# A change to a kernel

A Trainium2 kernel in Tile for eight cores. Each change is traced through the code before it is run; then its result is given, and at the end why.

## The inputs

From the reference program:

~~~python
kernel_name = 'mk_conv_seq_d2_conv_nchw512_r4_beae93'
~~~

The reference program's inputs, by name, type and shape, before any split over the cores:

~~~text
x: bfloat16 [16, 128, 32, 32]
L0_conv_norm_w: bfloat16 [128]
L0_conv_norm_b: bfloat16 [128]
L0_conv_qkv_w: bfloat16 [384, 128]
L0_conv_qkv_b: bfloat16 [384]
L0_conv_proj_w: bfloat16 [128, 128]
L0_conv_proj_b: bfloat16 [128]
L1_conv_norm1_w: bfloat16 [1, 128, 1, 1]
L1_conv_conv_w: bfloat16 [128, 128]
L1_conv_conv_b: bfloat16 [128]
L1_conv_norm2_w: bfloat16 [1, 128, 1, 1]
L1_conv_ffn_w1: bfloat16 [512, 128]
L1_conv_ffn_b1: bfloat16 [512]
L1_conv_ffn_w2: bfloat16 [128, 512]
L1_conv_ffn_b2: bfloat16 [128]
~~~

## The kernel

This version passes the check below.

~~~python
import concourse.bass as bass
import concourse.tile as tile
from concourse import mybir
from concourse.libnrt import (
    PhysicalAddress,
    get_dma_mask_from_physical,
    logical_to_physical_core_id,
)
F32 = mybir.dt.float32
BF16 = mybir.dt.bfloat16
I32 = mybir.dt.int32
ACTF = mybir.ActivationFunctionType
ALU = mybir.AluOpType
ET = mybir.EngineType
C = 128
L = 1024
NIMG = 2
BLOCKS = [(0, 0, 512), (0, 512, 512), (1, 0, 512), (1, 512, 256), (1, 768, 256)]
NB = len(BLOCKS)
LAG = 2
UG = 3
TAIL = [3, 2, 0, 4, 2, 3, 4, 2, 4, 3, 4, 2, 3, 1, 4, 0, 3, 4, 4, 2, 3, 1, 4, 2, 3, 4, 4, 3, 4]
WARM = (4, 12)
SAFE = 82944.0
def input_shard_spec():
    return {"x": (("core_a", "core_b", "hbm"), None, None, None)}
def kernel(tc, ins, outs):
    nc = tc.nc
    ins = {k: v[tuple(slice(None) for _ in v.shape)] for k, v in ins.items()}
    out = outs[0][:, :, :, :]
    out_v = out.rearrange("(r i) c h w -> i c r (h w)", i=NIMG)
    x_v = ins["x"].rearrange("i c h w -> i c (h w)")
    from contextlib import ExitStack
    with ExitStack() as es:
        cst = es.enter_context(tc.tile_pool(name="cst", bufs=1))
        stg = es.enter_context(tc.tile_pool(name="stg", bufs=1))
        ppool = es.enter_context(tc.tile_pool(name="pp", bufs=6))
        wk = es.enter_context(tc.tile_pool(name="wk", bufs=2))
        wl = es.enter_context(tc.tile_pool(name="wl", bufs=1))
        fb = es.enter_context(tc.tile_pool(name="fb", bufs=2))
        ps_s = es.enter_context(
            tc.tile_pool(name="ps_s", bufs=2, space=bass.MemoryType.PSUM)
        )
        ps_m = es.enter_context(
            tc.tile_pool(name="ps_m", bufs=2, space=bass.MemoryType.PSUM)
        )
        def misc(shape=(C, 512), dt=F32):
            return ps_m.tile(list(shape), dt, name="misc", tag="m")
        def stile():
            return ps_s.tile([C, UG * 512], F32, name="sps", tag="s")
        recv = [stg.tile([C, 8, w], BF16, name=f"recv{b}") for b, (_, _, w) in enumerate(BLOCKS)]
        ysb = [stg.tile([C, w], BF16, name=f"ysb{b}") for b, (_, _, w) in enumerate(BLOCKS)]
        cc = es.enter_context(
            tc.collective(
                replica_groups=[list(range(8))],
                shared_outs=[r[:] for r in recv],
                sems=NB,
            )
        )
        ms = tc.manual_schedule(engines={ET.PE, ET.Activation, ET.DVE, ET.Pool})
        es.enter_context(ms)
        xs = [cst.tile([C, L], BF16, name=f"x{i}") for i in range(NIMG)]
        nc.sync.dma_start(out=xs[0][:, 0:512], in_=x_v[0, :, 0:512])
        nc.scalar.dma_start(out=xs[0][:, 512:1024], in_=x_v[0, :, 512:1024])
        qw_nat = cst.tile([C, 3, C], BF16, name="qw_nat")
        nc.sync.dma_start(
            out=qw_nat[:], in_=ins["L0_conv_qkv_w"].rearrange("(t p) c -> p t c", p=C)
        )
        NV = 7
        vecs = cst.tile([NV, C], BF16, name="vecs")
        vec_srcs = [
            ins["L0_conv_norm_w"],
            ins["L0_conv_norm_b"],
            ins["L0_conv_proj_b"],
            ins["L1_conv_conv_b"],
            ins["L1_conv_ffn_b2"],
            ins["L1_conv_norm1_w"].rearrange("a c h w -> (a c h w)"),
            ins["L1_conv_norm2_w"].rearrange("a c h w -> (a c h w)"),
        ]
        qb_row = cst.tile([1, 3 * C], BF16, name="qb_row")
        b1_row = cst.tile([1, 4 * C], BF16, name="b1_row")
        nc.scalar.dma_start(out=vecs[0:1, :], in_=vec_srcs[0][None, :])
        nc.sync.dma_start(out=vecs[1:2, :], in_=vec_srcs[1][None, :])
        nc.scalar.dma_start(out=qb_row[:], in_=ins["L0_conv_qkv_b"][None, :])
        nc.scalar.preload_act_table_set("exp_and_others")
        nc.sync.dma_start(out=xs[1][:], in_=x_v[1])
        for i in range(2, 7):
            nc.sync.dma_start(out=vecs[i : i + 1, :], in_=vec_srcs[i][None, :])
        nc.sync.dma_start(out=b1_row[:], in_=ins["L1_conv_ffn_b1"][None, :])
        pw_nat = cst.tile([C, C], BF16, name="pw_nat")
        nc.sync.dma_start(out=pw_nat[:], in_=ins["L0_conv_proj_w"])
        cw_nat = cst.tile([C, C], BF16, name="cw_nat")
        nc.sync.dma_start(out=cw_nat[:], in_=ins["L1_conv_conv_w"])
        w1_nat = cst.tile([C, 4, C], BF16, name="w1_nat")
        nc.sync.dma_start(
            out=w1_nat[:], in_=ins["L1_conv_ffn_w1"].rearrange("(t p) c -> p t c", p=C)
        )
        w2_nat = cst.tile([C, 4 * C], BF16, name="w2_nat")
        nc.sync.dma_start(out=w2_nat[:], in_=ins["L1_conv_ffn_w2"])
        ident = cst.tile([C, C], BF16, name="ident")
        identf = cst.tile([C, C], F32, name="identf")
        nc.gpsimd.memset(identf[:], 0.0)
        nc.gpsimd.affine_select(
            out=identf[:], in_=identf[:], compare_op=ALU.not_equal, fill=1.0, base=0,
            pattern=[[-1, C]], channel_multiplier=1,
        )
        neg_half = cst.tile([C, 8], F32, name="neg_half")
        nc.gpsimd.memset(neg_half[:], -0.5)
        vT = [cst.tile([C, 8, 8, 32], BF16, name=f"vT{i}") for i in range(NIMG)]
        pw_pad = cst.tile([C, 8, 32], BF16, name="pw_pad")
        mneg = cst.tile([C, 4, 4, 32], BF16, name="mneg")
        nc.gpsimd.memset(vT[0][:, :, :, 16:32], 1.0)
        nc.gpsimd.memset(mneg[:], 0.0)
        nc.gpsimd.memset(pw_pad[:], 0.0)
        ones_b = cst.tile([C, C], BF16, name="ones_b")
        nc.vector.memset(ones_b[:], 1.0)
        junk = cst.tile([C, 512], BF16, name="junk")
        nc.vector.memset(junk[:], 0.0)
        ones_r = cst.tile([1, 512], BF16, name="ones_r")
        nc.vector.memset(ones_r[:], 1.0)
        mean_col = cst.tile([C, 1], BF16, name="mean_col")
        nc.vector.memset(mean_col[:], 1.0 / C)
        wqT = cst.tile([C, 8, 32], BF16, name="wqT")
        wkT = cst.tile([C, 8, 32], BF16, name="wkT")
        wvT = cst.tile([C, 8, 16], BF16, name="wvT")
        nc.vector.memset(wqT[:], 0.0)
        nc.vector.memset(wkT[:], 0.0)
        brow = cst.tile([1, 3, 8, 32], BF16, name="brow")
        nc.vector.memset(brow[:], 0.0)
        nc.vector.memset(brow[:, 1, :, 16:17], 1.0)
        nc.vector.tensor_copy(ident[:], identf[:])
        gsum = cst.tile([C, 32], F32, name="gsum")
        nc.vector.tensor_reduce(
            out=gsum[:], in_=identf[:].rearrange("p (g k) -> p g k", k=4),
            axis=mybir.AxisListType.X, op=ALU.add,
        )
        gmat = cst.tile([C, 32, 4], F32, name="gmat")
        nc.vector.tensor_scalar(
            out=gmat[:], in0=gsum[:, :, None].to_broadcast([C, 32, 4]),
            scalar1=0.25, scalar2=None, op0=ALU.mult,
        )
        hid = [cst.tile([C, L], BF16, name=f"hid{i}") for i in range(NIMG)]
        qT = [[cst.tile([C, L], BF16, name=f"q{i}{g}") for g in range(2)] for i in range(NIMG)]
        kT = [[cst.tile([C, L], BF16, name=f"k{i}{g}") for g in range(2)] for i in range(NIMG)]
        vcol = cst.tile([C, NV], F32, name="vcol")
        bcol = cst.tile([C, 6], F32, name="bcol")
        bvb = cst.tile([C, 2], BF16, name="bvb")
        pbias = cst.tile([C, 1], F32, name="pbias")
        pwT = cst.tile([C, 2, C], BF16, name="pwT")
        cwT = cst.tile([C, C], BF16, name="cwT")
        w1T = cst.tile([C, 4 * C], BF16, name="w1T")
        w2T = cst.tile([C, 4, C], BF16, name="w2T")
        dsel = cst.tile([C, 4], BF16, name="dsel")
        hsel = cst.tile([C, 4], BF16, name="hsel")
        hselh = cst.tile([C, 4], F32, name="hselh")
        NW, NBB, PB, CB, B2, N1W, N2W = range(7)
        gnt = {}
        def gn_stats(i, h):
            if h == 0:
                gnt[i] = cst.tile([C, 2, 6], F32, name=f"bnst{i}")
            nc.vector.bn_stats(
                out=gnt[i][:, h, :], in_=xs[i][:, 512 * h : 512 * h + 512]
            )
        def gn_mm(i):
            st = gnt[i]
            mv = wk.tile([C, 2], F32, name="mv", tag="mv")
            nc.vector.bn_aggr(out=mv[:], in_=st[:].rearrange("p a b -> p (a b)"))
            st2 = wk.tile([C, 2], F32, name="st2", tag="st2")
            nc.vector.tensor_copy(st2[:, 0:1], mv[:, 0:1])
            nc.vector.scalar_tensor_tensor(
                out=st2[:, 1:2], in0=mv[:, 0:1], scalar=mv[:, 0:1], in1=mv[:, 1:2],
                op0=ALU.mult, op1=ALU.add,
            )
            gnt[i] = st2
        def gn_mm2(i):
            st2 = gnt[i]
            gps = misc((C, 2))
            nc.tensor.matmul(
                gps[:], lhsT=gmat[:].rearrange("p g k -> p (g k)"), rhs=st2[:],
                start=True, stop=True,
            )
            gm = wk.tile([C, 4], F32, name="gm", tag="gm")
            nc.vector.tensor_copy(gm[:, 0:2], gps[:])
            nc.vector.scalar_tensor_tensor(
                out=gm[:, 2:3], in0=gm[:, 0:1], scalar=gm[:, 0:1], in1=gm[:, 1:2],
                op0=ALU.mult, op1=ALU.subtract,
            )
            nc.vector.tensor_scalar(
                out=gm[:, 2:3], in0=gm[:, 2:3], scalar1=-1.0, scalar2=1e-5,
                op0=ALU.mult, op1=ALU.add,
            )
            rs = wk.tile([C, 3], F32, name="rs", tag="rs")
            nc.gpsimd.tensor_tensor(
                out=rs[:, 0:1], in0=gm[:, 2:3], in1=neg_half[:, 0:1], op=ALU.pow
            )
            gnt[i] = (gm, rs)
        def gn_scale(i):
            gm, rs = gnt[i]
            nc.vector.tensor_tensor(
                out=rs[:, 1:2], in0=rs[:, 0:1], in1=vcol[:, NW : NW + 1], op=ALU.mult
            )
            nc.vector.scalar_tensor_tensor(
                out=rs[:, 2:3], in0=gm[:, 0:1], scalar=rs[:, 1:2],
                in1=vcol[:, NBB : NBB + 1], op0=ALU.mult, op1=ALU.subtract,
            )
            for h in range(2):
                nc.vector.tensor_scalar(
                    out=hid[i][:, 512 * h : 512 * h + 512],
                    in0=xs[i][:, 512 * h : 512 * h + 512],
                    scalar1=rs[:, 1:2], scalar2=rs[:, 2:3],
                    op0=ALU.mult, op1=ALU.subtract,
                )
        def qk_mm(dst_ps, i, s, g, c0, n):
            w = (wqT, wkT)[s]
            nc.tensor.matmul(
                dst_ps,
                lhsT=w[:, 4 * g : 4 * g + 4, :].rearrange("c h k -> c (h k)"),
                rhs=hid[i][:, c0 : c0 + n],
                start=True, stop=True,
            )
        def qk_evac(src_ps, i, s, g, c0, n, act=False):
            dst = (qT, kT)[s][i][g][:, c0 : c0 + n]
            bias = bcol[:, 2 * s + g : 2 * s + g + 1]
            if act:
                nc.scalar.activation(out=dst, in_=src_ps, func=ACTF.Identity, bias=bias)
            else:
                nc.vector.tensor_scalar(
                    out=dst, in0=src_ps, scalar1=bias, scalar2=None, op0=ALU.add,
                )
        def warm_up(sp, cols):
            nc.tensor.matmul(
                sp[:, 0:cols], lhsT=ones_b[:], rhs=junk[:, 0:cols],
                start=True, stop=True,
            )
        wt = stile()
        for r in range(10):
            warm_up(wt, 256)
        gn_stats(0, 0)
        gn_stats(0, 1)
        gn_mm(0)
        gn_mm2(0)
        for r in range(WARM[0]):
            warm_up(wt, 128)
        tp = misc((C, 3, C), BF16)
        for t in range(3):
            nc.tensor.transpose(tp[:, t, :], qw_nat[:, t, :], ident[:])
        tpv = tp[:].rearrange("c t (a) -> c (t a)").rearrange("c (h k) -> c h k", k=48)
        sa = stile()
        vps = sa[:, 0:16].bitcast(BF16)
        nc.tensor.transpose(vps[:, 0:2], vecs[0:2, :], ident[0:2, 0:2])
        nc.vector.tensor_copy(vcol[:, 0:2], vps[:, 0:2])
        qbv = qb_row[:].rearrange("p (h k) -> p h k", k=48)
        for s in range(3):
            nc.vector.tensor_copy(brow[:, s, :, 0:16], qbv[:, :, 16 * s : 16 * s + 16])
        nc.vector.tensor_copy(wqT[:, :, 0:16], tpv[:, :, 0:16])
        nc.vector.tensor_copy(wkT[:, :, 0:16], tpv[:, :, 16:32])
        for s in range(3):
            for g in range(2):
                nc.tensor.matmul(
                    sa[:, 512 + 2 * s + g : 512 + 2 * s + g + 1],
                    lhsT=brow[:, s, 4 * g : 4 * g + 4, :].rearrange("p h k -> p (h k)"),
                    rhs=ones_b[0:1, 0:1],
                    start=True, stop=True,
                )
        for r in range(WARM[1]):
            warm_up(wt, 128)
        gn_scale(0)
        nc.vector.tensor_copy(bcol[:], sa[:, 512:518])
        sb = stile()
        qk_mm(sb[:, 0:512], 0, 0, 0, 0, 512)
        qk_mm(sb[:, 512:1024], 0, 1, 0, 0, 512)
        qk_evac(sb[:, 0:256], 0, 0, 0, 0, 256, act=True)
        qk_evac(sb[:, 256:512], 0, 0, 0, 256, 256)
        qk_evac(sb[:, 512:768], 0, 1, 0, 0, 256, act=True)
        qk_evac(sb[:, 768:1024], 0, 1, 0, 256, 256)
        nc.vector.tensor_copy(wvT[:], tpv[:, :, 32:48])
        nc.vector.tensor_reduce(
            out=hselh[:], in_=identf[:].rearrange("p (j k) -> p j k", k=32),
            axis=mybir.AxisListType.X, op=ALU.add,
        )
        nc.vector.tensor_copy(hsel[:], hselh[:])
        nc.vector.tensor_copy(
            dsel[:], identf[:].rearrange("p (j k) -> p j k", k=32)[:, :, 16]
        )
        def f_qk(i, s, g, h):
            ps = misc()
            qk_mm(ps[:], i, s, g, 512 * h, 512)
            qk_evac(ps[:], i, s, g, 512 * h, 512)
        def f_v(i, half):
            ps = misc()
            for t in range(4):
                nc.tensor.matmul(
                    ps[:, 128 * t : 128 * t + 128],
                    lhsT=hid[i][:, 128 * (4 * half + t) : 128 * (4 * half + t) + 128],
                    rhs=wvT[:].rearrange("c h k -> c (h k)"),
                    start=True, stop=True,
                )
            nc.vector.tensor_copy(
                vT[i][:, 4 * half : 4 * half + 4, :, 0:16],
                ps[:].rearrange("p (s h k) -> p s h k", s=4, h=8),
            )
        flag = [cst.tile([1, 1], I32, name=f"flag{i}") for i in range(NIMG + 1)]
        nmx = [cst.tile([C, 2, 2, 2], F32, name=f"nmx{i}") for i in range(NIMG)]
        sqt = {}
        def f_square(i, s, g, h):
            if (i, s, g) not in sqt:
                sqt[(i, s, g)] = wk.tile([C, L], BF16, name="sq", tag=f"sq{s}{g}", bufs=1)
            cols = slice(512 * h, 512 * h + 512)
            src = (qT, kT)[s][i][g]
            nc.vector.tensor_tensor(
                out=sqt[(i, s, g)][:, cols], in0=src[:, cols], in1=src[:, cols],
                op=ALU.mult,
            )
        def f_norm(i, parts):
            ps = misc((C, len(parts), 4, 4))
            for n_, (s, g, h) in enumerate(parts):
                for t in range(4):
                    c0 = 512 * h + 128 * t
                    nc.tensor.matmul(
                        ps[:, n_, t, :], lhsT=sqt[(i, s, g)][:, c0 : c0 + 128],
                        rhs=hsel[:], start=True, stop=True,
                    )
            for n_, (s, g, h) in enumerate(parts):
                nc.vector.tensor_reduce(
                    out=nmx[i][:, s, g, h : h + 1],
                    in_=ps[:, n_].rearrange("p t k -> p (t k)"),
                    axis=mybir.AxisListType.X, op=ALU.max,
                )
        def f_flag1(parts):
            mc = wk.tile([C, 2], BF16, name="mc", tag="mc")
            for s, ap in enumerate(parts):
                nc.vector.tensor_reduce(
                    out=mc[:, s : s + 1], in_=ap, axis=mybir.AxisListType.X, op=ALU.max
                )
            return mc
        def f_flag2(fl, mc):
            ps = misc((1, 2, C))
            for s in range(2):
                nc.tensor.matmul(
                    ps[:, s, :], lhsT=mc[:, s : s + 1], rhs=ident[:],
                    start=True, stop=True,
                )
            m2 = wk.tile([1, 4], F32, name="m2", tag="m2")
            nc.vector.tensor_reduce(
                out=m2[:, 0:2], in_=ps[:], axis=mybir.AxisListType.X, op=ALU.max,
            )
            nc.vector.tensor_tensor(
                out=m2[:, 2:3], in0=m2[:, 0:1], in1=m2[:, 1:2], op=ALU.mult
            )
            nc.vector.tensor_scalar(
                out=fl[:], in0=m2[:, 2:3], scalar1=SAFE, scalar2=None, op0=ALU.is_le,
            )
        def all_norms(i):
            return [nmx[i][:, s].rearrange("p g h -> p (g h)") for s in range(2)]
        def gen_pro0():
            f_v(0, 0)
            yield 0
            f_qk(0, 1, 0, 1)
            f_square(0, 0, 0, 0)
            f_square(0, 1, 0, 0)
            f_square(0, 1, 0, 1)
            yield 1
            f_qk(0, 0, 1, 0)
            yield 1
            f_qk(0, 1, 1, 0)
            yield 1
            f_norm(0, [(0, 0, 0), (1, 0, 0), (1, 0, 1)])
            mc = f_flag1([nmx[0][:, 0, 0, 0:1], nmx[0][:, 1, 0, :]])
            yield 1
            f_qk(0, 1, 1, 1)
            f_flag2(flag[2], mc)
            yield 1
            f_v(0, 1)
            f_square(0, 1, 1, 0)
            f_square(0, 1, 1, 1)
            yield 1
            f_qk(0, 0, 0, 1)
            yield 0
            f_qk(0, 0, 1, 1)
            yield 1
            f_norm(0, [(1, 1, 0), (1, 1, 1)])
            f_square(0, 0, 0, 1)
            f_square(0, 0, 1, 0)
            f_square(0, 0, 1, 1)
            yield 1
            f_norm(0, [(0, 0, 1), (0, 1, 0), (0, 1, 1)])
            mc = f_flag1(all_norms(0))
            yield 1
            f_flag2(flag[0], mc)
        def gen_w():
            vp = misc((C, 16), BF16)
            nc.tensor.transpose(vp[:, 0:NV], vecs[0:NV, :], ident[0:NV, 0:NV])
            nc.vector.tensor_copy(vcol[:, 2:NV], vp[:, 2:NV])
            nc.vector.tensor_copy(
                pw_pad[:, :, 0:16], pw_nat[:].rearrange("o (h k) -> o h k", k=16)
            )
            yield 1
            pp = misc((C, 2, C), BF16)
            for g in range(2):
                nc.tensor.transpose(
                    pp[:, g, :],
                    pw_pad[:, 4 * g : 4 * g + 4, :].rearrange("o h k -> o (h k)"),
                    ident[:],
                )
            nc.vector.tensor_copy(pwT[:], pp[:])
            nc.vector.tensor_copy(bvb[:], bcol[:, 4:6])
            yield 2
            pb = misc((C, 1))
            for g in range(2):
                nc.tensor.matmul(
                    pb[:], lhsT=pwT[:, g, :], rhs=bvb[:, g : g + 1],
                    start=(g == 0), stop=(g == 1),
                )
            nc.vector.tensor_tensor(
                out=pbias[:], in0=pb[:], in1=vcol[:, PB : PB + 1], op=ALU.add
            )
            yield 1
            cp = misc((C, C), BF16)
            nc.tensor.transpose(cp[:], cw_nat[:], ident[:])
            nc.vector.tensor_copy(cwT[:], cp[:])
            yield 1
            wp = misc((C, 4, C), BF16)
            for t in range(4):
                nc.tensor.transpose(wp[:, t, :], w1_nat[:, t, :], ident[:])
            nc.vector.tensor_scalar(
                out=w1T[:], in0=wp[:].rearrange("c t h -> c (t h)"),
                scalar1=vcol[:, N2W : N2W + 1], scalar2=None, op0=ALU.mult,
            )
            yield 1
            wp2 = misc((C, 4, C), BF16)
            for t in range(4):
                nc.tensor.transpose(wp2[:, t, :], w2_nat[:, C * t : C * t + C], ident[:])
            nc.vector.tensor_copy(w2T[:], wp2[:])
            yield 1
        def gen_img1():
            nc.gpsimd.memset(vT[1][:, :, :, 16:32], 1.0)
            gn_stats(1, 0)
            gn_stats(1, 1)
            yield 1
            gn_mm(1)
            yield 1
            gn_mm2(1)
            yield 2
            gn_scale(1)
            yield 2
            for g in range(2):
                for s in range(2):
                    for h in range(2):
                        f_qk(1, s, g, h)
                        yield 1
                        f_square(1, s, g, h)
                f_v(1, g)
                yield 2
                f_norm(1, [(0, g, 0), (0, g, 1)])
                yield 1
                f_norm(1, [(1, g, 0), (1, g, 1)])
                yield 1
            mc = f_flag1(all_norms(1))
            yield 1
            f_flag2(flag[1], mc)
        def put_max(i, parts):
            for g, hf in parts:
                mxs = fb.tile([C, 4, 4], F32, name="mxs", tag="mxs")
                for j in range(4):
                    rows = slice(32 * j, 32 * j + 32)
                    for tt in range(4):
                        t0 = 512 * hf + 128 * tt
                        sp = stile()
                        for h in range(2):
                            nc.tensor.matmul(
                                sp[:, 512 * h : 512 * h + 512],
                                lhsT=qT[i][g][rows, t0 : t0 + 128],
                                rhs=kT[i][g][rows, 512 * h : 512 * h + 512],
                                start=True, stop=True,
                            )
                        nc.vector.tensor_reduce(
                            out=mxs[:, tt, j : j + 1], in_=sp[:, 0:1024],
                            axis=mybir.AxisListType.X, op=ALU.max,
                        )
                nc.vector.tensor_scalar(
                    out=mneg[:, :, :, 16], in0=mxs[:], scalar1=-1.0, scalar2=None,
                    op0=ALU.mult,
                )
                sp = stile()
                for tt in range(4):
                    nc.tensor.matmul(
                        sp[:, 128 * tt : 128 * tt + 128],
                        lhsT=mneg[:, tt].rearrange("p h k -> p (h k)"),
                        rhs=ident[:], start=True, stop=True,
                    )
                qs = qT[i][g][:, 512 * hf : 512 * hf + 512]
                nc.vector.tensor_tensor(out=qs, in0=sp[:, 0:512], in1=qs, op=ALU.add)
        def unless_safe(fl, engines):
            safe = nc.values_load(
                fl[:], engines=engines, min_val=0, max_val=1,
                skip_runtime_bounds_check_because="result of a comparison",
            )
            return tc.If(safe == 0, preferred_fallthrough_block=False)
        an_t = {}
        def gen_norm(b, g, pv):
            w = BLOCKS[b][2]
            nt = w // C
            pvs = wk.tile([C, 512], BF16, name="pvs", tag="pvs")
            nc.vector.tensor_copy(pvs[:, 0:w], pv[:, 0:w])
            yield 1
            dps = misc((C, 4, 4))
            for t in range(nt):
                nc.tensor.matmul(
                    dps[:, t, :], lhsT=pvs[:, C * t : C * t + C], rhs=dsel[:],
                    start=True, stop=True,
                )
            rt = wk.tile([C, 4, 4], F32, name="rt", tag="rt")
            nc.vector.reciprocal(rt[:, 0:nt], dps[:, 0:nt])
            rx = wk.tile([C, 4, 4, 32], BF16, name="rx", tag="rx")
            nc.gpsimd.tensor_copy(
                rx[:, 0:nt], rt[:, 0:nt, :, None].to_broadcast([C, nt, 4, 32])
            )
            yield 2
            rb = misc()
            for t in range(nt):
                nc.tensor.matmul(
                    rb[:, C * t : C * t + C],
                    lhsT=rx[:, t].rearrange("p j k -> p (j k)"),
                    rhs=ident[:], start=True, stop=True,
                )
            an = wk.tile([C, 512], BF16, name=f"an{g}", tag=f"an{g}")
            nc.vector.tensor_tensor(
                out=an[:, 0:w], in0=pvs[:, 0:w], in1=rb[:, 0:w], op=ALU.mult
            )
            an_t[(b, g)] = an
            yield 2
        def rms(b, src, nm, wcol=None):
            w = BLOCKS[b][2]
            nt = w // C
            sq = wk.tile([C, 512], BF16, name="rsq", tag="rsq")
            nc.vector.tensor_tensor(out=sq[:, 0:w], in0=src[:], in1=src[:], op=ALU.mult)
            yield 2
            mp = misc((C, 4))
            for t in range(nt):
                nc.tensor.matmul(
                    mp[:, t : t + 1], lhsT=sq[:, C * t : C * t + C], rhs=mean_col[:],
                    start=True, stop=True,
                )
            me = wk.tile([C, 4], F32, name="me", tag="me")
            nc.vector.tensor_scalar(
                out=me[:, 0:nt], in0=mp[:, 0:nt], scalar1=1e-8, scalar2=None, op0=ALU.add
            )
            rr = wk.tile([C, 4], BF16, name="rr", tag="rr")
            nc.gpsimd.tensor_tensor(
                out=rr[:, 0:nt], in0=me[:, 0:nt], in1=neg_half[:, 0:nt], op=ALU.pow
            )
            yield 3
            rb = misc()
            for t in range(nt):
                nc.tensor.matmul(
                    rb[:, C * t : C * t + C],
                    lhsT=rr[:, t : t + 1].to_broadcast([C, C]),
                    rhs=ident[:], start=True, stop=True,
                )
            xn = wl.tile([C, w], BF16, name=f"xn{nm}{b}")
            if wcol is None:
                nc.vector.tensor_tensor(out=xn[:], in0=src[:], in1=rb[:, 0:w], op=ALU.mult)
            else:
                nc.vector.scalar_tensor_tensor(
                    out=xn[:], in0=src[:], scalar=wcol, in1=rb[:, 0:w],
                    op0=ALU.mult, op1=ALU.mult,
                )
            rms_out[(b, nm)] = xn
        rms_out = {}
        def gen_l1(b):
            i, t0, w = BLOCKS[b]
            pp = misc()
            for g in range(2):
                nc.tensor.matmul(
                    pp[:, 0:w], lhsT=pwT[:, g, :], rhs=an_t[(b, g)][:, 0:w],
                    start=(g == 0), stop=(g == 1),
                )
            x1 = wl.tile([C, w], F32, name=f"x1{b}")
            nc.vector.scalar_tensor_tensor(
                out=x1[:], in0=pp[:, 0:w], scalar=pbias[:], in1=xs[i][:, t0 : t0 + w],
                op0=ALU.add, op1=ALU.add,
            )
            yield from rms(b, x1, "a", vcol[:, N1W : N1W + 1])
            yield "gate"
            h1 = wl.tile([C, w], BF16, name=f"h1{b}")
            nc.scalar.activation(out=h1[:], in_=rms_out[(b, "a")][:], func=ACTF.Gelu)
            yield 1
            cp = misc()
            nc.tensor.matmul(cp[:, 0:w], lhsT=cwT[:], rhs=h1[:], start=True, stop=True)
            x2 = wl.tile([C, w], F32, name=f"x2{b}")
            nc.vector.scalar_tensor_tensor(
                out=x2[:], in0=cp[:, 0:w], scalar=vcol[:, CB : CB + 1], in1=x1[:],
                op0=ALU.add, op1=ALU.add,
            )
            yield from rms(b, x2, "b")
            yield "gate"
            xn2 = rms_out[(b, "b")]
            h2 = wl.tile([C, 4, w], BF16, name=f"h2{b}")
            per = UG * 512 // w
            for t0_ in range(0, 4, per):
                n = min(per, 4 - t0_)
                fp = stile()
                for t in range(n):
                    o = fp[:, w * t : w * t + w]
                    nc.tensor.matmul(
                        o, lhsT=b1_row[:, C * (t0_ + t) : C * (t0_ + t) + C],
                        rhs=ones_r[:, 0:w], start=True, stop=False,
                    )
                    nc.tensor.matmul(
                        o, lhsT=w1T[:, C * (t0_ + t) : C * (t0_ + t) + C], rhs=xn2[:],
                        start=False, stop=True,
                    )
                nc.scalar.activation(
                    out=h2[:, t0_ : t0_ + n, :].rearrange("p t w -> p (t w)"),
                    in_=fp[:, 0 : n * w], func=ACTF.Gelu,
                )
            yield 2
            yp = misc()
            for t in range(4):
                nc.tensor.matmul(
                    yp[:, 0:w], lhsT=w2T[:, t, :], rhs=h2[:, t, :],
                    start=(t == 0), stop=(t == 3),
                )
            nc.vector.scalar_tensor_tensor(
                out=ysb[b][:], in0=yp[:, 0:w], scalar=vcol[:, B2 : B2 + 1], in1=x2[:],
                op0=ALU.add, op1=ALU.add,
            )
            send(b)
        def send(b):
            i, t0, w = BLOCKS[b]
            cols = slice(t0, t0 + w)
            for arm in tc.SwitchCoreId([ET.Pool, ET.SP]):
                rank = arm.logical % 8
                base = arm.logical - rank
                phys = [
                    logical_to_physical_core_id(base + r, arm.node_id_4)
                    for r in range(8)
                ]
                me = arm.pa.phys
                if rank == 0:
                    cc.wait_entry_barrier(synchronizes=[recv[b][:]])
                    nc.sync.dma_start(out=out_v[i, :, 0, cols], in_=ysb[b][:])
                    total = sum(
                        get_dma_mask_from_physical(phys[r], me).bit_count()
                        for r in range(1, 8)
                    )
                    cc.wait_inc(cc.sems[b], total, acquire=[recv[b][:]])
                    nc.sync.dma_start(
                        out=out_v[i, :, 1:8, cols], in_=recv[b][:, 1:8, :]
                    )
                else:
                    pa = PhysicalAddress.from_phys(phys[0], node_id=arm.node_id_4)
                    cc.remote_dma(
                        recv[b][:, rank, :], ysb[b][:],
                        remote_sem=cc.sems[b], pid=pa.pnc, routing_id=pa.rid,
                        dma_engine_mask=get_dma_mask_from_physical(me, phys[0]),
                    )
        units = [
            (b, g, sg, j)
            for b in range(NB) for g in range(2)
            for sg in range(8 * BLOCKS[b][2] // 512) for j in range(4)
        ]
        groups = [units[n : n + UG] for n in range(0, len(units), UG)]
        NS = len(groups)
        ptiles = {}
        pvt = {}
        last_step = {}
        for n, grp in enumerate(groups):
            for u in grp:
                last_step[u[0]] = n
        def emit_s(n, pt=None, warm=0):
            sp = stile()
            if warm:
                warm_up(sp, warm)
            for u, (b, g, sg, j) in enumerate(groups[n]):
                i, t0, w = BLOCKS[b]
                for k in range(512 // w):
                    st = sg * (512 // w) + k
                    nc.tensor.matmul(
                        sp[:, 512 * u + w * k : 512 * u + w * k + w],
                        lhsT=kT[i][g][32 * j : 32 * j + 32, 128 * st : 128 * st + 128],
                        rhs=qT[i][g][32 * j : 32 * j + 32, t0 : t0 + w],
                        start=True, stop=True,
                    )
            if pt is None:
                pt = ppool.tile([C, UG * 512], BF16, name="pt", tag="pt")
            w = 512 * len(groups[n])
            nc.scalar.activation(
                out=pt[:, 0:w], in_=sp[:, 0:w], func=ACTF.Exp, scale=0.25
            )
            return pt
        def emit_pv(n, pt):
            for u, (b, g, sg, j) in enumerate(groups[n]):
                i, t0, w = BLOCKS[b]
                if (b, g) not in pvt:
                    pvt[(b, g)] = misc()
                pv = pvt[(b, g)]
                for k in range(512 // w):
                    st = sg * (512 // w) + k
                    nc.tensor.matmul(
                        pv[32 * j : 32 * j + 32, 0:w],
                        lhsT=vT[i][:, st, 4 * g + j, :],
                        rhs=pt[:, 512 * u + w * k : 512 * u + w * k + w],
                        start=(st == 0), stop=(st == 7),
                        skip_group_check=True,
                    )
                    if (st, j) == (7, 3):
                        post.append((b, g, pv))
        post = []
        fill = {}
        gated = {}
        def add(name, gen, n, prio):
            fill[name] = [gen, n, prio]
        def run(name, n):
            f = fill[name]
            r = next(f[0], "end")
            print('LOG', n, name, r)
            if r == "end":
                del fill[name]
            elif r == "gate":
                gated[name] = fill.pop(name)
            else:
                f[1] = n + r
            return r
        def open_gate(name, n):
            f = gated.pop(name)
            f[1] = n
            f[2] = 30 + name
            fill[name] = f
        def chain(b, g, pv):
            yield from gen_norm(b, g, pv)
            if g == 1:
                yield from gen_l1(b)
        def do_post(n):
            while post:
                b, g, pv = post.pop(0)
                name = b if g == 1 else (b, 0)
                add(name, chain(b, g, pv), n, -1)
                run(name, n)
                if g == 1:
                    fill[name][2] = 5 + b
        def fillers(n, k):
            for _ in range(k):
                ready = [(f[2], f[1], nm) for nm, f in fill.items() if f[1] <= n]
                if not ready:
                    return
                nm = min(ready, key=lambda r: r[0:2])[2]
                run(nm, n)
        G0 = 5
        G1 = 40
        MID = 62
        add("pro0", gen_pro0(), 0, -2)
        for n in range(NS):
            ptiles[n] = emit_s(n, warm=512 if n > 2 else 0)
            if n >= LAG:
                emit_pv(n - LAG, ptiles.pop(n - LAG))
            nb = len(post)
            do_post(n)
            if not nb:
                fillers(n, 2 if n in (0, 6) else 1)
            if n == 9:
                add("w", gen_w(), n, 0)
            if n == 9:
                add("i1", gen_img1(), n, -0.5)
            if n == G0:
                with unless_safe(flag[2], [ET.PE, ET.DVE, ET.Activation]):
                    put_max(0, [(0, 0)])
                    for r in range(G0 + 1):
                        if r in ptiles:
                            emit_s(r, ptiles[r])
                        else:
                            pt = fb.tile([C, UG * 512], BF16, name="rpt", tag="rpt")
                            emit_s(r, pt)
                            emit_pv(r, pt)
            if n == 9:
                assert "pro0" not in fill, "pro0"
                with unless_safe(flag[0], [ET.PE, ET.DVE]):
                    put_max(0, [(1, 0), (0, 1), (1, 1)])
            if n == G1:
                assert "i1" not in fill, "i1"
                with unless_safe(flag[1], [ET.PE, ET.DVE]):
                    put_max(1, [(0, 0), (0, 1)])
            if n == G1 + 5:
                with unless_safe(flag[1], [ET.PE, ET.DVE]):
                    put_max(1, [(1, 0), (1, 1)])
            if n == MID:
                for nm in sorted(gated):
                    open_gate(nm, n)
                    run(nm, n)
        for n in range(NS - LAG, NS):
            emit_pv(n, ptiles.pop(n))
        do_post(NS)
        for nm in [z for z in fill if isinstance(z, tuple)]:
            while nm in fill:
                run(nm, NS)
        for b in TAIL:
            if b in gated:
                open_gate(b, NS)
            run(b, NS)
        assert not fill and not gated, (list(fill), list(gated))
~~~

## The check

Each version is built for the chip and then run in the instruction-level simulator with its race detector on. The run must end, and the outputs must be finite and agree with the reference within bounds. A version can fail by a data race, a semaphore race, a deadlock, NaN or inf, wrong values, a read of memory that it has not written, or a refusal by the build. The simulator fills memory that was never written with NaN and refuses most reads of bytes that still belong to an earlier tile. Tile gives a tile its slot at its first write; tiles of one tag take their slots in the order in which the code first writes them, while other ready work may be reordered; a deadlock over slots is found when the kernel is built.

## Change 1, to the kernel above

~~~diff
--- before.py
+++ after.py
@@ -19,8 +19,8 @@
 NB = len(BLOCKS)
 LAG = 2
 UG = 3
-TAIL = [3, 2, 0, 4, 2, 3, 4, 2, 4, 3, 4, 2, 3, 1, 4, 0, 3, 4, 4, 2, 3, 1, 4, 2, 3, 4, 4, 3, 4]
-WARM = (4, 12)
+TAIL = [0, 4, 3, 4, 3, 4, 2, 3, 1, 4, 2, 3, 3, 2, 4, 0, 3, 2, 4, 2, 4, 1, 4, 3, 2, 4, 4, 3, 4]
+WARM = (5, 16, 20)
 SAFE = 82944.0
 def input_shard_spec():
     return {"x": (("core_a", "core_b", "hbm"), None, None, None)}
@@ -66,7 +66,7 @@
         nc.sync.dma_start(
             out=qw_nat[:], in_=ins["L0_conv_qkv_w"].rearrange("(t p) c -> p t c", p=C)
         )
-        NV = 7
+        NV = 11
         vecs = cst.tile([NV, C], BF16, name="vecs")
         vec_srcs = [
             ins["L0_conv_norm_w"],
@@ -78,7 +78,6 @@
             ins["L1_conv_norm2_w"].rearrange("a c h w -> (a c h w)"),
         ]
         qb_row = cst.tile([1, 3 * C], BF16, name="qb_row")
-        b1_row = cst.tile([1, 4 * C], BF16, name="b1_row")
         nc.scalar.dma_start(out=vecs[0:1, :], in_=vec_srcs[0][None, :])
         nc.sync.dma_start(out=vecs[1:2, :], in_=vec_srcs[1][None, :])
         nc.scalar.dma_start(out=qb_row[:], in_=ins["L0_conv_qkv_b"][None, :])
@@ -86,7 +85,9 @@
         nc.sync.dma_start(out=xs[1][:], in_=x_v[1])
         for i in range(2, 7):
             nc.sync.dma_start(out=vecs[i : i + 1, :], in_=vec_srcs[i][None, :])
-        nc.sync.dma_start(out=b1_row[:], in_=ins["L1_conv_ffn_b1"][None, :])
+        nc.sync.dma_start(
+            out=vecs[7:11, :], in_=ins["L1_conv_ffn_b1"].rearrange("(t c) -> t c", c=C)
+        )
         pw_nat = cst.tile([C, C], BF16, name="pw_nat")
         nc.sync.dma_start(out=pw_nat[:], in_=ins["L0_conv_proj_w"])
         cw_nat = cst.tile([C, C], BF16, name="cw_nat")
@@ -106,18 +107,17 @@
         )
         neg_half = cst.tile([C, 8], F32, name="neg_half")
         nc.gpsimd.memset(neg_half[:], -0.5)
-        vT = [cst.tile([C, 8, 8, 32], BF16, name=f"vT{i}") for i in range(NIMG)]
+        vT = [[cst.tile([C, 4, 8, 32], BF16, name=f"vT{i}{h}") for h in range(2)] for i in range(NIMG)]
         pw_pad = cst.tile([C, 8, 32], BF16, name="pw_pad")
         mneg = cst.tile([C, 4, 4, 32], BF16, name="mneg")
-        nc.gpsimd.memset(vT[0][:, :, :, 16:32], 1.0)
+        for h in range(2):
+            nc.gpsimd.memset(vT[0][h][:, :, :, 16:32], 1.0)
         nc.gpsimd.memset(mneg[:], 0.0)
         nc.gpsimd.memset(pw_pad[:], 0.0)
         ones_b = cst.tile([C, C], BF16, name="ones_b")
         nc.vector.memset(ones_b[:], 1.0)
         junk = cst.tile([C, 512], BF16, name="junk")
         nc.vector.memset(junk[:], 0.0)
-        ones_r = cst.tile([1, 512], BF16, name="ones_r")
-        nc.vector.memset(ones_r[:], 1.0)
         mean_col = cst.tile([C, 1], BF16, name="mean_col")
         nc.vector.memset(mean_col[:], 1.0 / C)
         wqT = cst.tile([C, 8, 32], BF16, name="wqT")
@@ -139,9 +139,15 @@
             out=gmat[:], in0=gsum[:, :, None].to_broadcast([C, 32, 4]),
             scalar1=0.25, scalar2=None, op0=ALU.mult,
         )
-        hid = [cst.tile([C, L], BF16, name=f"hid{i}") for i in range(NIMG)]
-        qT = [[cst.tile([C, L], BF16, name=f"q{i}{g}") for g in range(2)] for i in range(NIMG)]
-        kT = [[cst.tile([C, L], BF16, name=f"k{i}{g}") for g in range(2)] for i in range(NIMG)]
+        hid = [[cst.tile([C, 512], BF16, name=f"hid{i}{h}") for h in range(2)] for i in range(NIMG)]
+        qT = [
+            [[cst.tile([C, 512], BF16, name=f"q{i}{g}{h}") for h in range(2)] for g in range(2)]
+            for i in range(NIMG)
+        ]
+        kT = [
+            [[cst.tile([C, 512], BF16, name=f"k{i}{g}{h}") for h in range(2)] for g in range(2)]
+            for i in range(NIMG)
+        ]
         vcol = cst.tile([C, NV], F32, name="vcol")
         bcol = cst.tile([C, 6], F32, name="bcol")
         bvb = cst.tile([C, 2], BF16, name="bvb")
@@ -153,7 +159,7 @@
         dsel = cst.tile([C, 4], BF16, name="dsel")
         hsel = cst.tile([C, 4], BF16, name="hsel")
         hselh = cst.tile([C, 4], F32, name="hselh")
-        NW, NBB, PB, CB, B2, N1W, N2W = range(7)
+        NW, NBB, PB, CB, B2, N1W, N2W, B1 = range(8)
         gnt = {}
         def gn_stats(i, h):
             if h == 0:
@@ -205,21 +211,20 @@
             )
             for h in range(2):
                 nc.vector.tensor_scalar(
-                    out=hid[i][:, 512 * h : 512 * h + 512],
+                    out=hid[i][h][:],
                     in0=xs[i][:, 512 * h : 512 * h + 512],
                     scalar1=rs[:, 1:2], scalar2=rs[:, 2:3],
                     op0=ALU.mult, op1=ALU.subtract,
                 )
-        def qk_mm(dst_ps, i, s, g, c0, n):
+        def qk_mm(dst_ps, i, s, g, h):
             w = (wqT, wkT)[s]
             nc.tensor.matmul(
                 dst_ps,
                 lhsT=w[:, 4 * g : 4 * g + 4, :].rearrange("c h k -> c (h k)"),
-                rhs=hid[i][:, c0 : c0 + n],
-                start=True, stop=True,
-            )
-        def qk_evac(src_ps, i, s, g, c0, n, act=False):
-            dst = (qT, kT)[s][i][g][:, c0 : c0 + n]
+                rhs=hid[i][h][:], start=True, stop=True,
+            )
+        def qk_evac(src_ps, i, s, g, h, act=False):
+            dst = (qT, kT)[s][i][g][h][:]
             bias = bcol[:, 2 * s + g : 2 * s + g + 1]
             if act:
                 nc.scalar.activation(out=dst, in_=src_ps, func=ACTF.Identity, bias=bias)
@@ -233,8 +238,8 @@
                 start=True, stop=True,
             )
         wt = stile()
-        for r in range(10):
-            warm_up(wt, 256)
+        for r in range(22):
+            warm_up(wt, 128)
         gn_stats(0, 0)
         gn_stats(0, 1)
         gn_mm(0)
@@ -245,7 +250,7 @@
         for t in range(3):
             nc.tensor.transpose(tp[:, t, :], qw_nat[:, t, :], ident[:])
         tpv = tp[:].rearrange("c t (a) -> c (t a)").rearrange("c (h k) -> c h k", k=48)
-        sa = stile()
+        sa = misc((C, 256))
         vps = sa[:, 0:16].bitcast(BF16)
         nc.tensor.transpose(vps[:, 0:2], vecs[0:2, :], ident[0:2, 0:2])
         nc.vector.tensor_copy(vcol[:, 0:2], vps[:, 0:2])
@@ -257,7 +262,7 @@
         for s in range(3):
             for g in range(2):
                 nc.tensor.matmul(
-                    sa[:, 512 + 2 * s + g : 512 + 2 * s + g + 1],
+                    sa[:, 128 + 2 * s + g : 128 + 2 * s + g + 1],
                     lhsT=brow[:, s, 4 * g : 4 * g + 4, :].rearrange("p h k -> p (h k)"),
                     rhs=ones_b[0:1, 0:1],
                     start=True, stop=True,
@@ -265,14 +270,14 @@
         for r in range(WARM[1]):
             warm_up(wt, 128)
         gn_scale(0)
-        nc.vector.tensor_copy(bcol[:], sa[:, 512:518])
+        nc.vector.tensor_copy(bcol[:], sa[:, 128:134])
         sb = stile()
-        qk_mm(sb[:, 0:512], 0, 0, 0, 0, 512)
-        qk_mm(sb[:, 512:1024], 0, 1, 0, 0, 512)
-        qk_evac(sb[:, 0:256], 0, 0, 0, 0, 256, act=True)
-        qk_evac(sb[:, 256:512], 0, 0, 0, 256, 256)
-        qk_evac(sb[:, 512:768], 0, 1, 0, 0, 256, act=True)
-        qk_evac(sb[:, 768:1024], 0, 1, 0, 256, 256)
+        qk_mm(sb[:, 0:512], 0, 0, 0, 0)
+        qk_mm(sb[:, 512:1024], 0, 1, 0, 0)
+        for r in range(WARM[2]):
+            warm_up(wt, 128)
+        qk_evac(sb[:, 0:512], 0, 0, 0, 0)
+        qk_evac(sb[:, 512:1024], 0, 1, 0, 0, act=True)
         nc.vector.tensor_copy(wvT[:], tpv[:, :, 32:48])
         nc.vector.tensor_reduce(
             out=hselh[:], in_=identf[:].rearrange("p (j k) -> p j k", k=32),
@@ -284,40 +289,35 @@
         )
         def f_qk(i, s, g, h):
             ps = misc()
-            qk_mm(ps[:], i, s, g, 512 * h, 512)
-            qk_evac(ps[:], i, s, g, 512 * h, 512)
+            qk_mm(ps[:], i, s, g, h)
+            qk_evac(ps[:], i, s, g, h)
         def f_v(i, half):
             ps = misc()
             for t in range(4):
                 nc.tensor.matmul(
                     ps[:, 128 * t : 128 * t + 128],
-                    lhsT=hid[i][:, 128 * (4 * half + t) : 128 * (4 * half + t) + 128],
+                    lhsT=hid[i][half][:, 128 * t : 128 * t + 128],
                     rhs=wvT[:].rearrange("c h k -> c (h k)"),
                     start=True, stop=True,
                 )
             nc.vector.tensor_copy(
-                vT[i][:, 4 * half : 4 * half + 4, :, 0:16],
+                vT[i][half][:, :, :, 0:16],
                 ps[:].rearrange("p (s h k) -> p s h k", s=4, h=8),
             )
         flag = [cst.tile([1, 1], I32, name=f"flag{i}") for i in range(NIMG + 1)]
         nmx = [cst.tile([C, 2, 2, 2], F32, name=f"nmx{i}") for i in range(NIMG)]
         sqt = {}
         def f_square(i, s, g, h):
-            if (i, s, g) not in sqt:
-                sqt[(i, s, g)] = wk.tile([C, L], BF16, name="sq", tag=f"sq{s}{g}", bufs=1)
-            cols = slice(512 * h, 512 * h + 512)
-            src = (qT, kT)[s][i][g]
-            nc.vector.tensor_tensor(
-                out=sqt[(i, s, g)][:, cols], in0=src[:, cols], in1=src[:, cols],
-                op=ALU.mult,
-            )
+            src = (qT, kT)[s][i][g][h]
+            t = wk.tile([C, 512], BF16, name="sq", tag=f"sq{s}{g}{h}", bufs=1)
+            nc.vector.tensor_tensor(out=t[:], in0=src[:], in1=src[:], op=ALU.mult)
+            sqt[(i, s, g, h)] = t
         def f_norm(i, parts):
             ps = misc((C, len(parts), 4, 4))
             for n_, (s, g, h) in enumerate(parts):
                 for t in range(4):
-                    c0 = 512 * h + 128 * t
                     nc.tensor.matmul(
-                        ps[:, n_, t, :], lhsT=sqt[(i, s, g)][:, c0 : c0 + 128],
+                        ps[:, n_, t, :], lhsT=sqt[(i, s, g, h)][:, 128 * t : 128 * t + 128],
                         rhs=hsel[:], start=True, stop=True,
                     )
             for n_, (s, g, h) in enumerate(parts):
@@ -358,34 +358,35 @@
             f_qk(0, 1, 0, 1)
             f_square(0, 0, 0, 0)
             f_square(0, 1, 0, 0)
+            yield 1
+            f_qk(0, 0, 1, 0)
             f_square(0, 1, 0, 1)
-            yield 1
-            f_qk(0, 0, 1, 0)
-            yield 1
+            yield 0
             f_qk(0, 1, 1, 0)
             yield 1
             f_norm(0, [(0, 0, 0), (1, 0, 0), (1, 0, 1)])
             mc = f_flag1([nmx[0][:, 0, 0, 0:1], nmx[0][:, 1, 0, :]])
             yield 1
             f_qk(0, 1, 1, 1)
+            f_square(0, 0, 1, 0)
+            f_square(0, 1, 1, 0)
+            yield 1
             f_flag2(flag[2], mc)
+            f_square(0, 1, 1, 1)
             yield 1
             f_v(0, 1)
-            f_square(0, 1, 1, 0)
-            f_square(0, 1, 1, 1)
             yield 1
             f_qk(0, 0, 0, 1)
             yield 0
+            f_norm(0, [(0, 1, 0), (1, 1, 0), (1, 1, 1)])
+            f_square(0, 0, 0, 1)
+            yield 1
             f_qk(0, 0, 1, 1)
-            yield 1
-            f_norm(0, [(1, 1, 0), (1, 1, 1)])
-            f_square(0, 0, 0, 1)
-            f_square(0, 0, 1, 0)
             f_square(0, 0, 1, 1)
             yield 1
-            f_norm(0, [(0, 0, 1), (0, 1, 0), (0, 1, 1)])
+            f_norm(0, [(0, 0, 1), (0, 1, 1)])
             mc = f_flag1(all_norms(0))
-            yield 1
+            yield 0
             f_flag2(flag[0], mc)
         def gen_w():
             vp = misc((C, 16), BF16)
@@ -433,7 +434,8 @@
             nc.vector.tensor_copy(w2T[:], wp2[:])
             yield 1
         def gen_img1():
-            nc.gpsimd.memset(vT[1][:, :, :, 16:32], 1.0)
+            for h in range(2):
+                nc.gpsimd.memset(vT[1][h][:, :, :, 16:32], 1.0)
             gn_stats(1, 0)
             gn_stats(1, 1)
             yield 1
@@ -464,13 +466,12 @@
                 for j in range(4):
                     rows = slice(32 * j, 32 * j + 32)
                     for tt in range(4):
-                        t0 = 512 * hf + 128 * tt
                         sp = stile()
                         for h in range(2):
                             nc.tensor.matmul(
                                 sp[:, 512 * h : 512 * h + 512],
-                                lhsT=qT[i][g][rows, t0 : t0 + 128],
-                                rhs=kT[i][g][rows, 512 * h : 512 * h + 512],
+                                lhsT=qT[i][g][hf][rows, 128 * tt : 128 * tt + 128],
+                                rhs=kT[i][g][h][rows, :],
                                 start=True, stop=True,
                             )
                         nc.vector.tensor_reduce(
@@ -488,7 +489,7 @@
                         lhsT=mneg[:, tt].rearrange("p h k -> p (h k)"),
                         rhs=ident[:], start=True, stop=True,
                     )
-                qs = qT[i][g][:, 512 * hf : 512 * hf + 512]
+                qs = qT[i][g][hf][:]
                 nc.vector.tensor_tensor(out=qs, in0=sp[:, 0:512], in1=qs, op=ALU.add)
         def unless_safe(fl, engines):
             safe = nc.values_load(
@@ -603,17 +604,14 @@
                 for t in range(n):
                     o = fp[:, w * t : w * t + w]
                     nc.tensor.matmul(
-                        o, lhsT=b1_row[:, C * (t0_ + t) : C * (t0_ + t) + C],
-                        rhs=ones_r[:, 0:w], start=True, stop=False,
-                    )
-                    nc.tensor.matmul(
                         o, lhsT=w1T[:, C * (t0_ + t) : C * (t0_ + t) + C], rhs=xn2[:],
-                        start=False, stop=True,
-                    )
-                nc.scalar.activation(
-                    out=h2[:, t0_ : t0_ + n, :].rearrange("p t w -> p (t w)"),
-                    in_=fp[:, 0 : n * w], func=ACTF.Gelu,
-                )
+                        start=True, stop=True,
+                    )
+                for t in range(n):
+                    nc.scalar.activation(
+                        out=h2[:, t0_ + t, :], in_=fp[:, w * t : w * t + w],
+                        func=ACTF.Gelu, bias=vcol[:, B1 + t0_ + t : B1 + t0_ + t + 1],
+                    )
             yield 2
             yp = misc()
             for t in range(4):
@@ -678,8 +676,10 @@
                     st = sg * (512 // w) + k
                     nc.tensor.matmul(
                         sp[:, 512 * u + w * k : 512 * u + w * k + w],
-                        lhsT=kT[i][g][32 * j : 32 * j + 32, 128 * st : 128 * st + 128],
-                        rhs=qT[i][g][32 * j : 32 * j + 32, t0 : t0 + w],
+                        lhsT=kT[i][g][st // 4][
+                            32 * j : 32 * j + 32, 128 * (st % 4) : 128 * (st % 4) + 128
+                        ],
+                        rhs=qT[i][g][t0 // 512][32 * j : 32 * j + 32, t0 % 512 : t0 % 512 + w],
                         start=True, stop=True,
                     )
             if pt is None:
@@ -699,7 +699,7 @@
                     st = sg * (512 // w) + k
                     nc.tensor.matmul(
                         pv[32 * j : 32 * j + 32, 0:w],
-                        lhsT=vT[i][:, st, 4 * g + j, :],
+                        lhsT=vT[i][st // 4][:, st % 4, 4 * g + j, :],
                         rhs=pt[:, 512 * u + w * k : 512 * u + w * k + w],
                         start=(st == 0), stop=(st == 7),
                         skip_group_check=True,
@@ -714,7 +714,6 @@
         def run(name, n):
             f = fill[name]
             r = next(f[0], "end")
-            print('LOG', n, name, r)
             if r == "end":
                 del fill[name]
             elif r == "gate":
@@ -754,14 +753,6 @@
             ptiles[n] = emit_s(n, warm=512 if n > 2 else 0)
             if n >= LAG:
                 emit_pv(n - LAG, ptiles.pop(n - LAG))
-            nb = len(post)
-            do_post(n)
-            if not nb:
-                fillers(n, 2 if n in (0, 6) else 1)
-            if n == 9:
-                add("w", gen_w(), n, 0)
-            if n == 9:
-                add("i1", gen_img1(), n, -0.5)
             if n == G0:
                 with unless_safe(flag[2], [ET.PE, ET.DVE, ET.Activation]):
                     put_max(0, [(0, 0)])
@@ -773,7 +764,6 @@
                             emit_s(r, pt)
                             emit_pv(r, pt)
             if n == 9:
-                assert "pro0" not in fill, "pro0"
                 with unless_safe(flag[0], [ET.PE, ET.DVE]):
                     put_max(0, [(1, 0), (0, 1), (1, 1)])
             if n == G1:
@@ -783,6 +773,14 @@
             if n == G1 + 5:
                 with unless_safe(flag[1], [ET.PE, ET.DVE]):
                     put_max(1, [(1, 0), (1, 1)])
+            nb = len(post)
+            do_post(n)
+            if not nb:
+                fillers(n, 2 if n in (0, 1, 6, 8) else 1)
+            if n == 8:
+                add("w", gen_w(), n, 0)
+            if n == 8:
+                add("i1", gen_img1(), n, -0.5)
             if n == MID:
                 for nm in sorted(gated):
                     open_gate(nm, n)
~~~

### Trace

1. The diff, hunk by hunk.
 - `TAIL` reordered and `WARM` given a third entry.
 - `NV` 7 to 11; `b1_row` and `ones_r` removed; `vecs[7:11, :]` loaded instead.
 - `vT`, `hid`, `qT`, `kT` split into halves; `B1` = 7 added.
 - `sa` moves from tag "s" (3 banks) to tag "m" (1 bank), its bias columns now 128:134.
 - Whole-bank evacuations of `sb`; `WARM[2]` matmuls on `wt`.
 - `sq` tags become per half, bufs=1; `gen_pro0` reordered.
 - FFN bias moves from a matmul into the Gelu `bias`.
 - The `unless_safe` blocks now precede `do_post`/`fillers`; `pro0` assert dropped; filler counts and the add point change (n == 8).

2. Slots at start-up. Tag "m" has 2 slots: `gps` is read by the `gm` copy, then `tp` and `sa` are live. Does a third tile arrive early? The next is `f_v(0, 0)` at n=0, after the `bcol` copy and the `wvT` copy, the last readers. Tag "s": `wt` and `sb` fill both slots; `emit_s(0)` needs one, and `wt` is last written by the `WARM[2]` loop before it. PSUM totals 2×3 + 2×1 = 8 banks.

3. `sa` in one bank. The transpose writes `vps[:, 0:2]`, then six matmuls with `start=True` write columns 128 to 133. Each clears written bits but no data (PSUM page of the Trainium skill), and none accumulates. The DVE read of `vps` and the PE writes share a bank but also one tensor, so Tile orders them. `sb[:, 0:512]` on DVE and `sb[:, 512:1024]` on ACT are different banks.

4. Is `flag[2]` written before the moved block at n=5? `gen_pro0` by hand:
 - n=0 (k=2): `f_v(0,0)`; then k g0 h1 with two squares, ready at 1.
 - n=1 (k=2): q g1 h0, yield 0; k g1 h0, ready at 2.
 - n=2: norm and `f_flag1`. n=3: k g1 h1. n=4: `f_flag2(flag[2], mc)`.
 - n=5 reads the flag afterwards. Groups 0 to 5 reach unit 17, sg 4, hence `kT[0][0][1]`, written at n=0. Replay of `emit_pv` covers r=0..3, sg up to 2, only `vT[0][0]`. Tiles 4 and 5 are still in `ptiles`.

5. Remaining prologue: n=5 `f_v(0,1)`; n=6 (k=2) q g0 h1, then a norm; n=7 q g1 h1; n=8 (k=2) last norm, then `f_flag2(flag[0])` and end. `emit_pv(5)` at n=7 first needs `vT[0][1]`, written at n=5. The n=9 block reads `flag[0]` after n=8, and unit 32 (g=1) first enters group 10. The three norm lists cover all eight (s,g,h); each square follows its own `f_qk` or start-up `qk_evac` and precedes its norm.

6. Does `assert "i1" not in fill` hold at n=40, now tested before that trip's filler? Post steps fall at 12, 23, 33; `(0,0)` takes 13, 15, 17. i1 runs 9, 10, 11, 14, 16, 18, 19, 20, 21, 24, 25, 26, 27, 28, 29, 30, 32, 35, 37, 39. `(1,0)` takes 34, 36, 38. At 39 i1 writes `flag[1]` and ends. It holds, with one trip to spare. Image 1 starts at unit 128, group 42; g=1 of block 2 starts in group 53, after the block at 45.

7. Does `TAIL` match what remains? w runs 22, 31, 40 to 43, ends 45. A g=1 chain takes 12 calls. Chain 0: 23, 46, 48, 50, 52, gate 57. Chain 1: 44, 47, 49, 51, 53, gate 59. At 62 both resume; 0 at 63, 67, gate 75; 1 at 64, 69, gate 80. Chain 2: 65, 66, 68, 70, 73, gate 78. Chain 3: 76, 79, 83, 85. NS = 86, and chain 4 makes one call in `do_post(NS)`. Remaining: 2, 2, 6, 8, 11. The new list counts 0 twice, 1 twice, 2 six times, 3 eight times, 4 eleven times: 29, exact. `w` ends before any `gen_l1` projection.

8. Slots in that order. Tag "pvs": at most two live (chain 0 with `(1,0)`, then with chain 1; chain 3 with `(4,0)`). Tag "rr", bufs 2: chains 0, 1 and 2 write at 67, 69, 73, while chain 0 reads at 75. Is this a cycle? The Pool write at 73 waits for PE's read at 75; PE's work at 74 needs `rx` written by Pool at 72, and the read at 75 needs only chain 0's `rr`. It drains.

9. The new tail has one such place too. `rr` of 4 (index 9), 3 (index 12), 2 (index 13); 4 reads at index 14. That read depends on its own finished `rr`, and PE needs nothing from Pool's third write before it. The `me` slots were already read by Pool. `send(0)` at index 15 comes after. Tag "rsq" has at most two live: 4's ends at index 9, and 2 and 3 are written at 10 and 11. The sends stay in block order 0, 1, 2, 3, 4. No cycle.

10. Square slots, bufs=1: image 1 first writes `sq000` at n=18; image 0's last norm is at n=8.

11. FFN bias. Row 7+t of `vecs` holds channels 128t..128t+127; the transpose puts channel p of chunk t into `vcol[p, 7+t]`, matching the output partition of `w1T` chunk t. `vp` is 16 wide; an 11-element 2-byte transpose also zeroes slot 11 (PSUM page of the Trainium skill), inside the tile and unread. `vcol[:, 2:11]` is written in w's first step, before any Gelu. The bias is an fp32 [128,1] pointer, which the ScalarE page of the Trainium skill permits. With w=256, two chunks share a bank; a later `start=True` keeps the earlier data, and all matmuls precede the ACT reads.

12. Half-tile indices: block 4 has t0=768, giving `qT[1][g][1]`, columns 256:512. `st`=7 gives half 1, columns 384:512; `vT[..][1][:, 3]`. The middle case `st`=4 gives half 1, column 0. All are in bounds. Removing two [1,512] rows outweighs four more columns in `vecs` and `vcol`.

13. Weighing: no fault was found. The riskiest places are the third `rr` tile in the tail, closed by chain 4's independent read at index 14, and the i1 assert, closed by the end at n=39. The forecast is a pass.

Verdict before the run: it passes the check (chance of passing: 88 in 100).

### Result

The version passed the check.

## Why change 1 passed

A near version deadlocked:

~~~text
concourse.bass_interp.DeadlockException: Deadlock detected!
Tile misc_276 (needed by I-277, InstMatmult from kernel.py::255) is waiting for a slot of tag 'm' of pool 'ps_m' (bufs=2); all of that tag's slots are held by misc_228, misc_272.
If the tiles on a line above must be live at the same time, raise bufs= for their tag or give some of them another tag.
Core 0, ins I-278, InstTensorCopy from kernel.py::256 deadlocked waiting for instruction I-277, InstMatmult from kernel.py::255 to complete in instruction I-278
Core 0, ins I-279, InstTensorCopy from kernel.py::259 deadlocked waiting for instruction I-278, InstTensorCopy from kernel.py::256 to start in instruction I-279
[cut]
~~~

From that version to this one:

~~~diff
--- before.py
+++ after.py
@@ -238,5 +238,5 @@
                 start=True, stop=True,
             )
-        wt = misc()
+        wt = stile()
         for r in range(22):
             warm_up(wt, 128)
@@ -272,11 +272,11 @@
         gn_scale(0)
         nc.vector.tensor_copy(bcol[:], sa[:, 128:134])
-        sb, sc = stile(), stile()
+        sb = stile()
         qk_mm(sb[:, 0:512], 0, 0, 0, 0)
-        qk_mm(sc[:, 0:512], 0, 1, 0, 0)
+        qk_mm(sb[:, 512:1024], 0, 1, 0, 0)
         for r in range(WARM[2]):
             warm_up(wt, 128)
         qk_evac(sb[:, 0:512], 0, 0, 0, 0)
-        qk_evac(sc[:, 0:512], 0, 1, 0, 0, act=True)
+        qk_evac(sb[:, 512:1024], 0, 1, 0, 0, act=True)
         nc.vector.tensor_copy(wvT[:], tpv[:, :, 32:48])
         nc.vector.tensor_reduce(
@@ -715,5 +715,4 @@
             f = fill[name]
             r = next(f[0], "end")
-            print('LOG', n, name, r)
             if r == "end":
                 del fill[name]
~~~

Tile's slot rule, given by the task and message, decides the case: a tile takes a slot at its first write and holds it until its last use.

The tightest place is start-up, where both PSUM tags have `bufs=2`. In the near version `wt = misc()` puts the warm-up tile in tag 'm'. It stays live through the `WARM[2]` loop. `tp` takes the other slot once `gps` is read, and is needed until `nc.vector.tensor_copy(wvT[:], tpv[:, :, 32:48])`. `sa = misc((C, 256))` is then a third live tile.

The message fits exactly: misc_276 (`sa`) waits, misc_228 and misc_272 (`wt` and `tp`) hold the slots, and the stuck InstMatmult I-277 is the `vps` transpose. I-278, the `vcol` copy, waits for it. Tile finds this while building.

`wt = stile()` leaves 'm' to `tp` and `sa`. Tag 's' then has room: `sb` is one tile beside `wt`, which is still written after it. `emit_s(0)` comes after the `WARM[2]` loop, so its tile can take `wt`'s slot.

On a chip. No chip run of this version is shown, and a pass in the simulator leaves that open.

The trace in hindsight. The forecast was right. Step 2 decided it: `tp` and `sa` fill tag 'm', `wt` and `sb` fill tag 's', and the near run confirms that a third 'm' tile deadlocks. Step 13 nevertheless ranked the third `rr` tile and the i1 assert as riskiest.

Step 6 is false in "with one trip to spare": i1 ends in the filler of n=39, the last before the assert at n=40, which now precedes that trip's fillers. A slip of one trip would fail, so the slack is 0.

Step 12 is false in "four more columns in `vecs`": `vecs` gains four rows, 7 to 11, and only `vcol` gains columns.

The `TAIL` counts 2, 2, 6, 8, 11 (29 in all) recount correctly. The pass settles the `rr` and assert doubts for this build.

To carry over. When a change moves a long-lived PSUM tile between two tags of `bufs=2`, count the live tiles of each tag at every first write, up to each tile's last write or read, including late warm-up matmuls.
